# A change to a kernel

A Trainium2 kernel in Tile for eight cores. Each change is traced through the code before it is run; then its result is given, and at the end why.

## The inputs

From the reference program:

~~~python
kernel_name = 'mk_macaron_d1_jaxref_r8_a09fb3'
_drawn_inputs = setup_float32
def setup_float32(seed: int=0):
    np.random.seed(seed)
    _w = jnp.asarray
    def _L0_attn_setup():
        import jax, jax.numpy as jnp
        import numpy as np
        HIDDEN = 256
        HEADS = 16
        HEAD_DIM = HIDDEN // HEADS
        NEG = -10000000000.0
        key = jax.random.key(0)
        k1, k2, k3 = jax.random.split(key, 3)
        x = jax.random.normal(k1, (2, 256, HIDDEN), dtype=jnp.float32)
        w_qkv = jax.random.normal(k2, (HIDDEN, 3 * HIDDEN), dtype=jnp.float32) / np.sqrt(HIDDEN)
        w_out = jax.random.normal(k3, (HIDDEN, HIDDEN), dtype=jnp.float32) / np.sqrt(HIDDEN)
        return {'x': x, 'w_qkv': w_qkv, 'w_out': w_out}
    _L0_attn_in = _L0_attn_setup()
    def _L0_ffn_setup():
        import jax, jax.numpy as jnp
        import numpy as np
        B, S, H, E, I, TOPK = (1, 128, 256, 16, 128, 2)
        SCALE = 1.0
        key = jax.random.key(0)
        k0, k1, k2, k3 = jax.random.split(key, 4)
        hidden_states = jax.random.normal(k0, (B, S, H), dtype=jnp.float32)
        gate_w = jax.random.normal(k1, (E, H), dtype=jnp.float32) * 0.02
        gate_up_proj = jax.random.normal(k2, (E, H, 2 * I), dtype=jnp.float32) / np.sqrt(H)
        down_proj = jax.random.normal(k3, (E, I, H), dtype=jnp.float32) / np.sqrt(I)
        return {'hidden_states': hidden_states, 'gate_w': gate_w, 'gate_up_proj': gate_up_proj, 'down_proj': down_proj}
    _L0_ffn_in = _L0_ffn_setup()
    _d = {'L0_attn_x': _L0_attn_in['x'], 'L0_attn_w_qkv': _L0_attn_in['w_qkv'], 'L0_attn_w_out': _L0_attn_in['w_out'], 'L0_ffn_gate_w': _L0_ffn_in['gate_w'], 'L0_ffn_gate_up_proj': _L0_ffn_in['gate_up_proj'], 'L0_ffn_down_proj': _L0_ffn_in['down_proj']}
    _x0 = _d['L0_attn_x']
    _d['L0_attn_x'] = jax.random.normal(jax.random.fold_in(jax.random.key(0), 1), (16, 256, 256), dtype=_x0.dtype)
    del _x0
    return _d
def setup_float32(seed=0):
    import zlib
    import numpy as np
    out = dict(_drawn_inputs(seed))
    spreads = {}
    factors = {}
    for name, (base, spread) in spreads.items():
        noise = np.random.default_rng([zlib.crc32(name.encode()), seed]).standard_normal(out[name].shape)
        drawn = base * np.exp(spread * noise) if base else spread * noise
        out[name] = jnp.asarray(drawn.astype(out[name].dtype))
    for name, factor in factors.items():
        out[name] = (out[name] * factor).astype(out[name].dtype)
    return out
def setup_inputs():
    return {k: jnp.asarray(v).astype(jnp.bfloat16) for k, v in setup_float32(0).items()}
~~~

## The kernel

This version passes the check below.

~~~python
import numpy as np
import ml_dtypes
import concourse.bass as bass
from concourse import mybir
from concourse.bass import MemoryType
from concourse.libnrt import PhysicalAddress, get_dma_mask_from_physical, logical_to_physical_core_id
BF = mybir.dt.bfloat16
F32 = mybir.dt.float32
U16 = mybir.dt.uint16
ALU = mybir.AluOpType
ACT = mybir.ActivationFunctionType
P = 128
EPS = 1e-5
LO = 1e-20
NW0 = 16
HI = 1e30
ENG = (mybir.EngineType.PE, mybir.EngineType.Activation, mybir.EngineType.DVE)
def input_shard_spec():
    return {"L0_attn_x": (("core_a", "core_b", "hbm"), None, None)}
def _consts():
    c = np.zeros((P, 128 + 32 + 128 + 128 + 128), np.float32)
    c[:, 0:128] = np.eye(P)
    for t in range(P):
        c[t, 128 + (127 - t) // 4] = 16.0 ** ((127 - t) % 4)
    c[:, 160:288] = 1.0
    blk = (np.arange(P) // 32) % 2
    c[:, 288:416] = (blk == 0)[None, :]
    c[:, 416:544] = (blk == 1)[None, :]
    m = np.zeros((P, 2), np.float32)
    m[:, 0] = (np.arange(P) // 16) % 2 == 0
    m[:, 1] = (np.arange(P) // 16) % 2 == 1
    return c.astype(ml_dtypes.bfloat16), m
def kernel(tc, ins, outs):
    nc = tc.nc
    x_d = ins["L0_attn_x"]
    wqkv_d = ins["L0_attn_w_qkv"]
    wout_d = ins["L0_attn_w_out"]
    gw_d = ins["L0_ffn_gate_w"]
    gup_d = ins["L0_ffn_gate_up_proj"]
    dn_d = ins["L0_ffn_down_proj"]
    out_d = outs[0]
    cb, cm = _consts()
    cb_d = nc.inline_tensor(cb, name="kconst_bf")
    cm_d = nc.inline_tensor(cm, name="kconst_f32")
    from contextlib import ExitStack
    with ExitStack() as es:
        W = es.enter_context(tc.tile_pool(name="w", bufs=1))
        A = es.enter_context(tc.tile_pool(name="act", bufs=1))
        T = es.enter_context(tc.tile_pool(name="tmp", bufs=2))
        PS = es.enter_context(tc.tile_pool(name="ps", bufs=2, space=MemoryType.PSUM))
        block = es.enter_context(ExitStack())
        block.enter_context(tc.block(schedule_with_timeline_sim=True))
        cur = [0]
        def tmp(shape, dt, name):
            return T.tile(shape, dt, name=f"{name}_{cur[0]}")
        def ps(shape, dt, name):
            return PS.tile(shape, dt, name=name, tag=f"ps{cur[0]}")
        wmb = [PS.tile([P, 512], F32, name="wm", tag="sc", bufs=4)]
        def warm(src, n):
            w = src.shape[1]
            with tc.high_priority(offset=-4000):
                for _ in range(n):
                    nc.tensor.matmul(wmb[0][:, 0:w], src[:, 0:128], src, start=True, stop=True)
        x0 = A.tile([P, 4, 256], BF, name="x0")
        xv = x_d.rearrange("s (tt p) h -> p (s tt) h", p=P)
        nc.sync.dma_start(out=x0[:, 0:2, :], in_=xv[:, 0:2, :])
        cst = W.tile([P, 544], BF, name="cst")
        nc.scalar.dma_start(out=cst[:], in_=cb_d[:, :])
        gwn = W.tile([16, 256], BF, name="gwn")
        nc.scalar.dma_start(out=gwn[:], in_=gw_d[:, :])
        nc.sync.dma_start(out=x0[:, 2:4, :], in_=xv[:, 2:4, :])
        msk = W.tile([P, 2], F32, name="msk")
        nc.scalar.dma_start(out=msk[:], in_=cm_d[:, :])
        gv = gup_d.rearrange("(a b) (g q) n -> a g b (q n)", a=4, g=32)
        wgh = [W.tile([P, 4, 1024], BF, name=f"wg{h}") for h in range(2)]
        for h in range(2):
            for a in range(4):
                nc.sync.dma_start(out=wgh[h][32 * a : 32 * a + 32], in_=gv[a, :, :, 1024 * h : 1024 * h + 1024])
        wg = [wgh[q // 4][:, :, (q % 4) * 256 : (q % 4 + 1) * 256] for q in range(8)]
        wdt = W.tile([P, 4, 1024], BF, name="wd")
        dv = dn_d.rearrange("(a b) (g q) n -> a g b (q n)", a=4, g=32)
        for a in range(4):
            nc.sync.dma_start(out=wdt[32 * a : 32 * a + 32], in_=dv[a])
        wd = [wdt[:, :, q * 256 : (q + 1) * 256] for q in range(4)]
        wqkv = W.tile([P, 2, 768], BF, name="wqkv")
        nc.sync.dma_start(out=wqkv[:], in_=wqkv_d.rearrange("(c p) n -> p c n", p=P))
        wout = W.tile([P, 2, 256], BF, name="wout")
        nc.sync.dma_start(out=wout[:], in_=wout_d.rearrange("(c p) n -> p c n", p=P))
        wz = W.tile([P, 256], BF, name="wz")
        nc.vector.memset(wz[:].bitcast(F32), 0.0)
        warm(wz[:], NW0)
        ident = cst[:, 0:128]
        msel = cst[:, 128:160]
        ones = cst[:, 160:288]
        selk = [cst[:, 288:416], cst[:, 416:544]]
        cmask = W.tile([P, 2, 256], F32, name="cmask")
        nc.gpsimd.memset(cmask[:], 0.0)
        nc.gpsimd.affine_select(
            out=cmask[:], in_=cmask[:], pattern=[[128, 2], [-1, 256]], compare_op=ALU.is_ge,
            fill=-1e30, base=0, channel_multiplier=1,
        )
        idf = W.tile([P, P], F32, name="idf")
        tri = W.tile([P, 2, 128], BF, name="tri")
        nc.gpsimd.memset(tri[:], 1.0)
        nc.gpsimd.affine_select(
            out=tri[:], in_=tri[:], pattern=[[0, 2], [1, 128]], compare_op=ALU.is_ge,
            fill=0.0, base=0, channel_multiplier=-1,
        )
        mhalf = W.tile([P, 4], F32, name="mhalf")
        nc.gpsimd.memset(mhalf[:], -0.5)
        mone = W.tile([P, 1], F32, name="mone")
        nc.gpsimd.memset(mone[:], -1.0)
        nc.gpsimd.tensor_copy(idf[:], ident)
        xz = [[[A.tile([P, 2, 128], BF, name=f"xz{s}_{t}_{j}") for j in range(4)] for t in range(2)] for s in range(2)]
        iz = [[[A.tile([P, 2, 128], BF, name=f"iz{s}_{t}_{h}") for h in range(2)] for t in range(2)] for s in range(2)]
        va = [A.tile([P, 2, 16, 17], BF, name=f"va{s}") for s in range(2)]
        def zero(eng, t):
            eng.memset(t[:].rearrange("p a b -> p (a b)").bitcast(F32), 0.0)
        for s in range(2):
            for t in range(2):
                for j in range(4):
                    zero(nc.gpsimd if s or t else nc.vector, xz[s][t][j])
        for s in range(2):
            for t in range(2):
                for h in range(2):
                    zero(nc.gpsimd, iz[s][t][h])
            nc.gpsimd.memset(va[s][:, :, :, 16:17], 1.0)
        cur[0] = 1
        gT_ps = ps([P, 2, 16], BF, "gT_ps")
        for c in range(2):
            nc.tensor.transpose(gT_ps[:, c, :], gwn[:, c * 128 : (c + 1) * 128], ident[0:16, 0:16])
        g1 = W.tile([P, 2, 16], BF, name="g1")
        nc.vector.tensor_copy(g1[:], gT_ps[:])
        gm_ps = ps([P, 16], F32, "gm_ps")
        for c in range(2):
            nc.tensor.matmul(gm_ps[:], ones, g1[:, c, :], start=(c == 0), stop=(c == 1))
        gsum = W.tile([P, 16], F32, name="gsum")
        nc.vector.tensor_scalar(gsum[:], gm_ps[:], -1.0, None, op0=ALU.mult)
        g1f = W.tile([P, 2, 16], F32, name="g1f")
        nc.gpsimd.tensor_copy(g1f[:], g1[:])
        def after(inst, prev):
            tc.add_manual_dep(
                inst.ins, prev.ins.name,
                mybir.DependencyInfo(mybir.DependencyClass.NoSync, mybir.DependencyReason.DATA),
                reason="one accumulation group open per PSUM bank",
            )
        def stats(x, mv):
            st = tmp([P, 6], F32, name="st")
            nc.vector.bn_stats(st[:], x)
            nc.vector.bn_aggr(mv, st[:])
        def rstd(mv, n, name):
            rs = tmp([P, n], F32, name=name)
            nc.gpsimd.tensor_scalar(rs[:], mv, EPS, 1.0, op0=ALU.add, op1=ALU.mult)
            nc.gpsimd.tensor_tensor(rs[:], rs[:], mhalf[:, 0:n], op=ALU.pow)
            return rs
        def transposes(tp, src, idn):
            for tt in range(len(src)):
                for c in range(2):
                    r = nc.tensor.transpose(
                        tp[:, c, tt * 128 : (tt + 1) * 128], src[tt][:, c * 128 : (c + 1) * 128], idn
                    )
            return r
        last_gu = [None]
        def ffn(s, x, raw, half_outer, done):
            tags, hr, cw, gu = [None] * 2, [None] * 2, [None] * 2, [None] * 2
            z, i_z = xz[s], iz[s]
            def prepare(tt):
                pre = ps([P, 512], F32, f"pre{tt}")
                tp = pre[:, 384:512].bitcast(BF).rearrange("p (c t) -> p c t", c=2)
                bank = PS.tile([P, 512], F32, name="rt", tag="sc", bufs=4)
                if raw:
                    xr_ps = bank[:, 0:128].bitcast(BF).rearrange("p (c t) -> p c t", c=2)
                else:
                    xr_ps = pre[:, 0:256].rearrange("p (c t) -> p c t", c=2)
                lg = bank[:, 384:400]
                tg = bank[:, 400:496]
                xdt = BF if raw else F32
                transposes(xr_ps, [x[tt]], ident if raw else idf[:])
                xr = tmp([P, 2, 128], xdt, name="xr" if raw else "xrf")
                nc.scalar.copy(xr[:], xr_ps)
                if raw:
                    warm(xr[:].rearrange("p a b -> p (a b)"), 3)
                mv = tmp([P, 2], F32, name="mv")
                xc = tmp([P, 256], BF, name="xc")
                stats(x[tt], mv[:])
                nc.vector.tensor_scalar(
                    xc[:].rearrange("p (q g) -> p q g", q=8), x[tt].rearrange("p (g q) -> p q g", q=8),
                    mv[:, 0:1], None, op0=ALU.subtract,
                )
                if raw or s == 0:
                    warm(xc[:], 3)
                transposes(tp, [xc[:]], ident)
                for j in range(4):
                    sl = slice(32 * j, 32 * j + 32)
                    zz = z[tt][j][sl]
                    if tt == 0:
                        nc.vector.tensor_copy(zz, tp[sl])
                    else:
                        nc.scalar.copy(zz, tp[sl])
                mm = [(c, (g1 if raw else g1f)[:, c, :]) for c in range(2)]
                for n, (c, g) in enumerate(mm):
                    nc.tensor.matmul(lg, xr[:, c, :], g, start=(n == 0), stop=(n == len(mm) - 1))
                mx = tmp([P, 8], F32, name="mx")
                ix = tmp([P, 8], U16, name="ix")
                ls = tmp([P, 16], F32, name="ls")
                nc.vector.scalar_tensor_tensor(ls[:], gsum[:], mv[:, 0:1], lg, op0=ALU.mult, op1=ALU.add)
                nc.vector.max(mx[:], ls[:])
                nc.vector.max_index(ix[:], mx[:], ls[:])
                tr = tmp([P, 2, 32], BF, name="tr")
                nc.vector.tensor_tensor(
                    tr[:], ix[:, 0:2].unsqueeze(2).to_broadcast([P, 2, 32]),
                    msel.unsqueeze(1).to_broadcast([P, 2, 32]), op=ALU.mult,
                )
                nc.tensor.matmul(tg[:, 0:64], ones, tr[:].rearrange("p b c -> p (b c)"), start=True, stop=True)
                for k in range(2):
                    nc.tensor.matmul(tg[:, 64:96], selk[k], tr[:, k, :], start=(k == 0), stop=(k == 1))
                tags[tt] = tmp([P, 96], U16, name="tags")
                nc.vector.tensor_copy(tags[tt][:], tg)
                if raw or s == 0:
                    warm(z[tt][0][:, 0, :], 5)
                rs = rstd(mv[:, 1:2], 1, "rsf")
                hr[tt] = tmp([P, 1], F32, name="hr")
                r2 = tmp([P, 1], F32, name="r2")
                nc.gpsimd.tensor_scalar(hr[tt][:], rs[:], 0.5, 1.0, op0=ALU.mult, op1=ALU.mult)
                nc.gpsimd.tensor_tensor(r2[:], hr[tt][:], hr[tt][:], op=ALU.mult)
                nrs = tmp([P, 1], F32, name="nrs")
                nc.gpsimd.tensor_scalar(nrs[:], rs[:], -1.0, 1.0, op0=ALU.mult, op1=ALU.mult)
                p = tmp([P, 2], F32, name="p")
                nc.scalar.activation(p[:], mx[:, 0:2], ACT.Exp, scale=nrs[:])
                nc.gpsimd.tensor_scalar(p[:], p[:], 1.0, 1.6e38, op0=ALU.add, op1=ALU.min)
                cs = tmp([P, 1], F32, name="cs")
                nc.gpsimd.tensor_tensor(cs[:], p[:, 0:1], p[:, 1:2], op=ALU.add)
                nc.gpsimd.tensor_tensor(cs[:], cs[:], mone[:], op=ALU.pow)
                cw[tt] = tmp([P, 2], F32, name="cw")
                nc.gpsimd.tensor_scalar(cw[tt][:], p[:], cs[:], r2[:], op0=ALU.mult, op1=ALU.mult)
            def split(tt):
                return not raw and s == 1 and tt == 1
            def part(tt, k):
                return gu[tt][k] if split(tt) else gu[tt][:, k, :]
            def gate_up(tt, k, qs):
                for q in qs:
                    r = nc.tensor.matmul_sparse(
                        part(tt, k), z[tt][q % 4][:, q // 4, :],
                        tags[tt][:, k * 32 : (k + 1) * 32], wg[q],
                        start=(q == 0 and (k == 0 or split(tt))), stop=(q == 7 and (k == 1 or split(tt))),
                    )
                    if raw and s == 1 and q == 0:
                        after(r, last_gu[0])
                last_gu[0] = r
            def expert_mid(tt):
                inter = tmp([P, 4, 2, 32], BF, name="inter")
                th = tmp([P, 2, 128], F32, name="th")
                for k in range(2) if split(tt) else [None]:
                    t, g = (th[:], gu[tt][:, :, 0:128]) if k is None else (th[:, k, :], gu[tt][k][:, 0:128])
                    nc.scalar.activation(t, g, ACT.Tanh, scale=hr[tt][:])
                    nc.vector.scalar_tensor_tensor(t, t, 1.0, g, op0=ALU.add, op1=ALU.mult)
                for k in range(2):
                    nc.vector.scalar_tensor_tensor(
                        inter[:, :, k, :], th[:, k, :].rearrange("p (g q) -> p q g", q=4),
                        cw[tt][:, 1 - k : 2 - k], part(tt, k)[:, 128:256].rearrange("p (g q) -> p q g", q=4),
                        op0=ALU.mult, op1=ALU.mult,
                    )
                if raw or s == 0:
                    warm(inter[:].rearrange("p a b c -> p (a b c)"), 3)
                return inter
            def down(tt, inter):
                iy = ps([P, 512], F32, "iy")
                itp = iy[:, 0:128].bitcast(BF).rearrange("p (a b) -> p a b", a=2)
                y = iy[:, 256:512]
                for qq in range(2):
                    nc.tensor.transpose(
                        itp[:, qq, :], inter[:, 2 * qq : 2 * qq + 2, :, :].rearrange("p a b c -> p (a b c)"), ident
                    )
                cp = nc.scalar.copy if tt == 0 else nc.vector.tensor_copy
                cp(i_z[tt][0][0:64], itp[0:64])
                cp(i_z[tt][1][64:128], itp[64:128])
                for q in range(4):
                    nc.tensor.matmul_sparse(
                        y, i_z[tt][q % 2][:, q // 2, :], tags[tt][:, 64:96], wd[q],
                        start=(q == 0), stop=(q == 3),
                    )
                done(tt, y)
            for tt in range(2):
                prepare(tt)
            yield
            for tt in range(2):
                gu[tt] = ps([P, 2, 256], F32, f"gu{tt}")
                if split(tt):
                    other = PS.tile([P, 512], F32, name="gu1k", tag="sc", bufs=4)
                    gu[tt] = (gu[tt][:, 0, :], other[:, 0:256])
            for qs in [range(0, 4), range(4, 8)] if half_outer else [range(8)]:
                for tt in range(2):
                    for k in range(2):
                        gate_up(tt, k, qs)
            yield
            mid = [expert_mid(tt) for tt in range(2)]
            for tt in range(2):
                down(tt, mid[tt])
            yield
        def attn_in(s, x):
            mv = tmp([P, 2, 2], F32, name="mva")
            xn = tmp([P, 2, 256], BF, name="xn")
            for tt in range(2):
                stats(x[:, tt, :], mv[:, tt, :])
            rs = [rstd(mv[:, tt, 1:2], 1, "rs") for tt in range(2)]
            for tt in range(2):
                nc.vector.tensor_scalar(
                    xn[:, tt, :], x[:, tt, :], mv[:, tt, 0:1], rs[tt][:],
                    op0=ALU.subtract, op1=ALU.mult,
                )
            tp = ps([P, 2, 256], BF, "xT")
            transposes(tp, [xn[:, 0, :], xn[:, 1, :]], ident)
            xt = tmp([P, 2, 256], BF, name="xt")
            (nc.scalar.copy if s == 0 else nc.vector.tensor_copy)(xt[:], tp[:])
            yield
            qT = tmp([P, 2, 2, 256], BF, name="qT")
            kT = tmp([P, 2, 256], BF, name="kT")
            for m in range(2):
                qk = ps([P, 2, 256], F32, "qk")
                for n, off in enumerate((256, 0)):
                    for c in range(2):
                        nc.tensor.matmul(
                            qk[:, n, :], wqkv[:, c, off + m * 128 : off + (m + 1) * 128], xt[:, c, :],
                            start=(c == 0), stop=(c == 1),
                        )
                nc.scalar.copy(kT[:, m, :], qk[:, 0, :])
                nc.vector.tensor_scalar(qT[:, 0, m, :], qk[:, 1, :], msk[:, 0:1], None, op0=ALU.mult)
                nc.scalar.activation(qT[:, 1, m, :], qk[:, 1, :], ACT.Copy, scale=msk[:, 1:2])
            def values():
                pv = ps([P, 2, 256], F32, "pv")
                for tt in range(2):
                    for c in range(2):
                        nc.tensor.matmul(
                            pv[:, tt, :], xt[:, c, tt * 128 : (tt + 1) * 128], wqkv[:, c, 512:768],
                            start=(c == 0), stop=(c == 1),
                        )
                nc.vector.tensor_copy(
                    va[s][:, :, :, 0:16], pv[:].rearrange("p t (h d) -> p t h d", h=16)
                )
            yield qT, kT, values
        def attn(s, x, qT, kT, values):
            heads = [(m, b, a) for m in range(2) for b in range(2) for a in range(4)]
            scores = [None] * 16
            pt = [tmp([P, 384], BF, name=f"pt{i}") for i in range(16)]
            for i, (m, b, a) in enumerate(heads):
                sc = PS.tile([P, 512], F32, name="sc", tag="sc", bufs=4)
                sl = slice(32 * a, 32 * a + 32)
                nc.tensor.matmul(
                    sc[:, 0:256], kT[sl, m, 0:128], qT[sl, b, m, :], start=True, stop=True,
                    tile_position=(32 * a, 0),
                )
                scores[i] = nc.tensor.matmul(
                    sc[:, 256:384], kT[sl, m, 128:256], qT[sl, b, m, 128:256],
                    start=True, stop=True, tile_position=(32 * a, 0),
                )
                if i == 3:
                    values()
                nc.scalar.activation(pt[i][:], sc[:, 0:384], ACT.Exp, scale=0.25)
                v3 = pt[i][:].rearrange("p (x n) -> p x n", n=128)[:, 0:3:2, :]
                if i % 4 == 0:
                    nc.vector.tensor_tensor(v3, v3, tri[:], op=ALU.mult)
                else:
                    nc.gpsimd.affine_select(
                        out=v3, in_=v3, pattern=[[0, 2], [1, 128]], compare_op=ALU.is_ge,
                        fill=0.0, base=0, channel_multiplier=-1,
                    )
            yield
            xo = A.tile([P, 2, 256], F32, name=f"x2_{s}")
            l = tmp([P, 2, 16], F32, name="l")
            def combine(guard):
                o = tmp([P, 2, 256], BF, name="o")
                pos = [ps([P, 16, 17], F32, f"po{tt}") for tt in range(2)]
                for i, (m, b, a) in enumerate(heads):
                    hd = m * 8 + a * 2 + b
                    r = nc.tensor.matmul(
                        pos[0][:, hd, :], pt[i][:, 0:128], va[s][:, 0, hd, :], start=True, stop=True
                    )
                    if guard:
                        after(r, scores[15])
                    for n, c in enumerate((128, 256)):
                        nc.tensor.matmul(
                            pos[1][:, hd, :], pt[i][:, c : c + 128], va[s][:, n, hd, :], start=(n == 0), stop=(n == 1)
                        )
                for tt in range(2):
                    po = pos[tt]
                    rc = tmp([P, 16, 1], F32, name="rc")
                    nc.vector.reciprocal(rc[:], po[:, :, 16:17])
                    if guard:
                        nc.vector.tensor_copy(l[:, tt, :], po[:, :, 16])
                    nc.vector.tensor_tensor(
                        o[:, tt, :].rearrange("p (h d) -> p h d", h=16), po[:, :, 0:16],
                        rc[:].to_broadcast([P, 16, 16]), op=ALU.mult,
                    )
                return o
            def project(o):
                ob = ps([P, 512], F32, "ob")
                otp = ob[:, 0:256].bitcast(BF).rearrange("p (c t) -> p c t", c=2)
                transposes(otp, [o[:, 0, :], o[:, 1, :]], ident)
                oT = tmp([P, 2, 256], BF, name="oT")
                nc.vector.tensor_copy(oT[:], otp)
                pr = ps([P, 2, 256], F32, "pr")
                for tt in range(2):
                    for c in range(2):
                        nc.tensor.matmul(
                            pr[:, tt, :], oT[:, c, tt * 128 : (tt + 1) * 128], wout[:, c, :],
                            start=(c == 0), stop=(c == 1),
                        )
                for tt in range(2):
                    nc.vector.tensor_tensor(xo[:, tt, :], pr[:, tt, :], x[:, tt, :], op=ALU.add)
            o = combine(True)
            lc = tmp([P, 2, 16], F32, name="lc")
            bad = tmp([P, 32], BF, name="bad")
            nc.vector.tensor_scalar(lc[:], l[:], LO, HI, op0=ALU.max, op1=ALU.min)
            nc.vector.tensor_tensor(
                bad[:], lc[:].rearrange("p a b -> p (a b)"), l[:].rearrange("p a b -> p (a b)"), op=ALU.not_equal
            )
            bp = ps([P, 32], F32, "bp")
            nc.tensor.matmul(bp[0:1, :], ones[:, 0:1], bad[:], start=True, stop=True)
            bi = tmp([P, 1], F32, name="bi")
            bu = tmp([P, 1], mybir.dt.int32, name="bu")
            nc.vector.reduce_sum(bi[0:1, :], bp[0:1, :], axis=mybir.AxisListType.X)
            nc.vector.tensor_copy(bu[0:1, :], bi[0:1, :])
            rv = nc.values_load(bu[0:1, 0:1], engines=ENG, min_val=0, max_val=4096)
            project(o)
            with tc.If(rv > 0):
                for i, (m, b, a) in enumerate(heads):
                    sl = slice(32 * a, 32 * a + 32)
                    sq = ps([P, 2, 256], F32, "sq")
                    for tt in range(2):
                        nc.tensor.matmul(
                            sq[:, tt, :], qT[sl, b, m, tt * 128 : (tt + 1) * 128], kT[sl, m, :],
                            start=True, stop=True, tile_position=(32 * a, 0),
                        )
                    sm = tmp([P, 2, 256], F32, name="sm")
                    nm = tmp([P, 2], F32, name="nm")
                    nc.vector.tensor_tensor(sm[:], sq[:], cmask[:], op=ALU.add)
                    nc.vector.reduce_max(nm[:], sm[:], axis=mybir.AxisListType.X)
                    nc.vector.tensor_scalar(nm[:], nm[:], -0.25, None, op0=ALU.mult)
                    pn = tmp([P, 2, 256], BF, name="pn")
                    for tt in range(2):
                        nc.scalar.activation(pn[:, tt, :], sm[:, tt, :], ACT.Exp, scale=0.25, bias=nm[:, tt : tt + 1])
                    pT = ps([P, 384], BF, "pT")
                    nc.tensor.transpose(pT[:, 0:128], pn[:, 0, 0:128], ident)
                    nc.tensor.transpose(pT[:, 128:256], pn[:, 1, 0:128], ident)
                    nc.tensor.transpose(pT[:, 256:384], pn[:, 1, 128:256], ident)
                    nc.vector.tensor_copy(pt[i][:], pT[:])
                project(combine(False))
            yield xo
        mine = [A.tile([P, 256], BF, name=f"mine{i}") for i in range(4)]
        def ffn1(s):
            cur[0] = s
            x1 = A.tile([P, 2, 256], F32, name=f"x1_{s}")
            xs = [x0[:, 2 * s + tt, :] for tt in range(2)]
            return x1, ffn(
                s, xs, True, True, lambda tt, y: nc.vector.tensor_tensor(x1[:, tt, :], y, xs[tt], op=ALU.add)
            )
        def ffn2(s, x2):
            cur[0] = s
            xs = [x2[:, tt, :] for tt in range(2)]
            return ffn(
                s, xs, False, False,
                lambda tt, y: nc.vector.tensor_tensor(mine[2 * s + tt][:], y, xs[tt], op=ALU.add),
            )
        def step(s, g):
            cur[0] = s
            return next(g)
        x1a, f1a = ffn1(0)
        x1b, f1b = ffn1(1)
        for i in (0, 1, 0, 0):
            step(i, (f1a, f1b)[i])
        ia = attn_in(0, x1a)
        step(0, ia)
        qka = step(0, ia)
        step(1, f1b)
        step(1, f1b)
        with tc.high_priority(offset=3000):
            ib = attn_in(1, x1b)
            step(1, ib)
        aa = attn(0, x1a, *qka)
        step(0, aa)
        qkb = step(1, ib)
        x2a = step(0, aa)
        ab = attn(1, x1b, *qkb)
        step(1, ab)
        wmb[0] = PS.tile([P, 512], F32, name="wm2", tag="sc", bufs=4)
        x2b = step(1, ab)
        fa = ffn2(0, x2a)
        step(0, fa)
        fb = ffn2(1, x2b)
        step(1, fb)
        step(0, fa)
        step(0, fa)
        step(1, fb)
        step(1, fb)
        block.close()
        every = [A.tile([P, 7, 256], BF, name=f"every{i}") for i in range(4)]
        ov = out_d.rearrange("(r s) (tt p) h -> s tt p r h", s=2, p=P)
        with tc.collective(
            replica_groups=[list(range(8))], shared_outs=[e[:] for e in every], sems=4
        ) as cc:
            for arm in tc.SwitchCoreId([mybir.EngineType.Pool, mybir.EngineType.SP]):
                rank = arm.logical % 8
                node = arm.node_id_4
                phys = [
                    logical_to_physical_core_id(arm.logical - rank + r, node, trn_type="TRN2") for r in range(8)
                ]
                masks = [get_dma_mask_from_physical(p, phys[0]) for p in phys]
                if rank:
                    pa = PhysicalAddress.from_phys(phys[0], node_id=node)
                    for i in range(4):
                        cc.remote_dma(
                            every[i][:, rank - 1, :], mine[i][:], remote_sem=cc.sems[i], pid=pa.pnc,
                            routing_id=pa.rid, dma_engine_mask=masks[rank],
                        )
                else:
                    cc.wait_entry_barrier(synchronizes=[e[:] for e in every])
                    for i in range(4):
                        nc.sync.dma_start(out=ov[i // 2, i % 2][:, 0:1, :], in_=mine[i][:].unsqueeze(1))
                        cc.wait_inc(cc.sems[i], sum(m.bit_count() for m in masks[1:]), acquire=[every[i][:]])
                        nc.sync.dma_start(out=ov[i // 2, i % 2][:, 1:8, :], in_=every[i][:])
~~~

## The check

Each version is built for the chip and then run in the instruction-level simulator with its race detector on. The run must end, and the outputs must be finite and agree with the reference within bounds. A version can fail by a data race, a semaphore race, a deadlock, NaN or inf, wrong values, a read of memory that it has not written, or a refusal by the build. The simulator fills memory that was never written with NaN and refuses most reads of bytes that still belong to an earlier tile. Tile gives a tile its slot at its first write; tiles of one tag take their slots in the order in which the code first writes them, while other ready work may be reordered; a deadlock over slots is found when the kernel is built.

## Change 1, to the kernel above

~~~diff
--- before.py
+++ after.py
@@ -366,7 +366,7 @@
                     )
             yield
             xo = A.tile([P, 2, 256], F32, name=f"x2_{s}")
-            l = tmp([P, 2, 16], F32, name="l")
+            rc = tmp([P, 2, 16], F32, name="rc")
             def combine(guard):
                 o = tmp([P, 2, 256], BF, name="o")
                 pos = [ps([P, 16, 17], F32, f"po{tt}") for tt in range(2)]
@@ -383,13 +383,10 @@
                         )
                 for tt in range(2):
                     po = pos[tt]
-                    rc = tmp([P, 16, 1], F32, name="rc")
-                    nc.vector.reciprocal(rc[:], po[:, :, 16:17])
-                    if guard:
-                        nc.vector.tensor_copy(l[:, tt, :], po[:, :, 16])
+                    nc.vector.reciprocal(rc[:, tt, :], po[:, :, 16])
                     nc.vector.tensor_tensor(
                         o[:, tt, :].rearrange("p (h d) -> p h d", h=16), po[:, :, 0:16],
-                        rc[:].to_broadcast([P, 16, 16]), op=ALU.mult,
+                        rc[:, tt, :].unsqueeze(2).to_broadcast([P, 16, 16]), op=ALU.mult,
                     )
                 return o
             def project(o):
@@ -409,17 +406,17 @@
                     nc.vector.tensor_tensor(xo[:, tt, :], pr[:, tt, :], x[:, tt, :], op=ALU.add)
             o = combine(True)
             lc = tmp([P, 2, 16], F32, name="lc")
-            bad = tmp([P, 32], BF, name="bad")
-            nc.vector.tensor_scalar(lc[:], l[:], LO, HI, op0=ALU.max, op1=ALU.min)
-            nc.vector.tensor_tensor(
-                bad[:], lc[:].rearrange("p a b -> p (a b)"), l[:].rearrange("p a b -> p (a b)"), op=ALU.not_equal
+            good = tmp([P, 32], BF, name="good")
+            nc.gpsimd.tensor_scalar(lc[:], rc[:], 1 / HI, 1 / LO, op0=ALU.max, op1=ALU.min)
+            nc.gpsimd.tensor_tensor(
+                good[:], lc[:].rearrange("p a b -> p (a b)"), rc[:].rearrange("p a b -> p (a b)"), op=ALU.is_equal
             )
             bp = ps([P, 32], F32, "bp")
-            nc.tensor.matmul(bp[0:1, :], ones[:, 0:1], bad[:], start=True, stop=True)
+            nc.tensor.matmul(bp[0:1, :], ones[:, 0:1], good[:], start=True, stop=True)
             bi = tmp([P, 1], F32, name="bi")
             bu = tmp([P, 1], mybir.dt.int32, name="bu")
             nc.vector.reduce_sum(bi[0:1, :], bp[0:1, :], axis=mybir.AxisListType.X)
-            nc.vector.tensor_copy(bu[0:1, :], bi[0:1, :])
+            nc.vector.tensor_scalar(bu[0:1, :], bi[0:1, :], -1.0, 32.0 * P, op0=ALU.mult, op1=ALU.add)
             rv = nc.values_load(bu[0:1, 0:1], engines=ENG, min_val=0, max_val=4096)
             project(o)
             with tc.If(rv > 0):
~~~

### Trace

**Step 1. The hunks.**
(a) `l` goes; `rc = tmp([P, 2, 16], F32, name="rc")` is now made once per `attn`, outside `combine`. Tag `rc_0` or `rc_1` in pool `T`, two buffers.
(b) In `combine`, the per-`tt` `rc` tile and the guarded copy into `l` go. The reciprocal writes `rc[:, tt, :]` from `po[:, :, 16]`, and the multiply broadcasts `rc[:, tt, :].unsqueeze(2)`.
(c) `bad` becomes `good`; the clamp and compare move from `nc.vector` to `nc.gpsimd`, read `rc`, use bounds `1 / HI` and `1 / LO`, and test `is_equal`.
(d) The matmul into `bp` takes `good`.
(e) The copy into `bu` becomes a `tensor_scalar` with -1.0 and `32.0 * P`.

**Step 2. Names and scopes.** `combine` no longer assigns `rc`, so inside it `rc` is the variable of `attn`, assigned before `combine` is defined or called. A search for `l` after the change finds no reader left: `lc` is computed from `rc`. `good` is written in full, [P, 32], before the matmul reads it. Names resolve.

**Step 3. Shapes in `combine`.** `po` is [P, 16, 17]; `po[:, :, 16]` is [P, 16] with a step of 17 elements, and the removed copy read that same view. The destination `rc[:, 0, :]` is [P, 16] at bytes 0 to 63 and `rc[:, 1, :]` is bytes 64 to 127. `unsqueeze(2)` gives [P, 16, 1], broadcast to [P, 16, 16], matching `po[:, :, 0:16]` and the rearranged `o[:, tt, :]`. Element (h, d) is divided by the sum of head h, as before. The multiply has one PSUM tensor, `po`, and one SBUF tensor, `rc`, which keeps the Trainium skill's PSUM rule that a Vector instruction takes at most one tensor input from PSUM.

**Step 4. Is `rc` complete before the guard reads it?** `combine(True)` runs its last loop for `tt` = 0 and 1, so both halves, 32 values, are written in all 128 partitions. Then `lc` reads `rc[:]`. The writer is Vector and the reader is GpSimd; both are accesses to a tracked tile, so a semaphore wait is generated from the write. No unwritten byte is read.

**Step 5. Are the operands legal on GpSimd?** `rc`, `lc` and `good` are all SBUF tiles from `T`. The Trainium skill's PSUM page forbids GpSimd any PSUM operand; the only PSUM source, `po`, is read by Vector, and `good` reaches `bp` through TensorE. Immediates 1e-30 and 1e20 are normal fp32 numbers. `tensor_scalar` with `min` and `tensor_tensor` already run on this engine in the FFN part. New here are `max`, `is_equal` and a bf16 result from fp32 inputs. The skill does not list comparison support on this engine op by op; the printed lines hold nothing that refuses it, and elementwise work is described as slower there, not as illegal. This remains the least certain point.

**Step 6. Pool to Pool through `lc`.** `lc` is written by one Pool instruction and read by the next. Each Q7 core serves its own 16 partitions, and both instructions run on partitions 0 to 127 with no shift, so core k reads what core k wrote; the tracked dependency on `lc` adds a wait anyway.

**Step 7. The arithmetic of the guard.** In a normal run a row sum l lies in a modest positive range: scores are scaled by 0.25 over 16 dimensions of normalized data. For l = 1, `rc` = 1 and the clamp returns 1; for l = 200, `rc` = 0.005 and the clamp returns it bit for bit. Then `good` = 1.0 everywhere. The matmul with `ones[:, 0:1]` gives 128 in each of 32 columns of `bp[0]`; the sum is 4096. `bu` = -1 × 4096 + 4096 = 0, exact in fp32 and exact as int32. `rv` = 0, inside `min_val=0, max_val=4096`, and the branch is skipped.
The ends: l = 0 gives inf, clamped to 1e20, unequal; l = inf gives 0, clamped to 1e-30, unequal. If all 4096 were bad the value is 4096, still in bounds. The sense is inverted twice, `is_equal` and 4096 minus the count, so the branch keeps its meaning.

**Step 8. Does the `If` now overwrite `rc` too early?** `combine(False)` writes `rc[:, tt, :]` on Vector, while the guard's readers are on Pool, which is absent from `ENG`. Would that write race with the clamp or compare? `rv` comes from `bu`, which comes from `bi`, `bp`, and `good`; `good` is the compare's result, so entry to the branch follows both Pool reads. The tracked write-after-read gives the same order. The first `o` multiply also read `rc`, and it sits on the same Vector queue with a tracked dependency. Pool needs no place in `ENG`, as the branch body has instructions only on TensorE, ScalarE and Vector.

**Step 9. Slots.** Tag `rc_0` now has one tile where it had up to four; `l_0` is gone and `good_0` replaces `bad_0`. Each is 128 bytes or less per partition, so space does not grow. The PSUM order in tag `ps0` is `po0`, `po1`, `bp`, `ob`, `pr`, unchanged. `bp` waits for `po0`, whose last reader is the `tt` = 0 multiply; nothing about that waits for `bp`. `bp` is freed by the `reduce_sum`, which now follows two Pool instructions; those depend only on `rc`. Could Pool's queue hold an earlier instruction that needs a later `ps0` slot? The scheduler issues ready work, and the `affine_select` calls of the other sequence depend on `pt` from the `sc` tag, not on `bp`. No cycle forms.

**Step 10. Removed waits.** The copy into `l` was an extra reader of `po`. The reciprocal and the multiply still read each `po`, so release of its bank still follows the last real read.

**Step 11. Weighing.** The riskiest new access is the Vector write of `rc` inside the `If` against Pool's guard reads; the chain from `good` through `bp`, `bi`, `bu` and `rv` closes it. The residual doubt is the support for `is_equal` with a bf16 output on GpSimd. No fault was found in values, ordering or slots, so the version is expected to pass.

Verdict before the run: it passes the check (chance of passing: 87 in 100).

### Result

The version was refused by the build.

~~~text
AssertionError: tensor_tensor on nc.gpsimd: is_equal with in0 dt.float32, in1 dt.float32 and out dt.bfloat16 has no Pool-engine datapath: with a floating-point out the Pool engine runs only pow, or add, subtract and mult on floating-point inputs (neuron-cc: NCC_IBIR766 "the Pool engine only supports pow/add/subtract/mult for float TensorTensor", or NCC_IXCG966 / NCC_IXCG083 when in0 is a 32- or 64-bit integer); use nc.vector.tensor_tensor
~~~

## Trying a fix

Step 5 and step 11 left the Pool support for `is_equal` open and then accepted it. The message settles it: a `tensor_tensor` on `nc.gpsimd` with `is_equal`, in0 and in1 float32 and out bfloat16 has no Pool datapath, because with a floating-point out Pool runs only pow, add, subtract and mult. The inputs are `lc` and `rc`, both F32, and the out is `good`, BF, so the line that moved the compare from `nc.vector` to `nc.gpsimd` is the fault. A repair can compute the same flags on an engine that has this `tensor_tensor` comparison. Vector ran `not_equal` on the same types before. A Pool `subtract` would still need a test against zero. The other printed Pool `tensor_tensor` calls use only add, mult and pow, so they stay.

~~~diff
--- before.py
+++ after.py
@@ -409,5 +409,5 @@
             good = tmp([P, 32], BF, name="good")
             nc.gpsimd.tensor_scalar(lc[:], rc[:], 1 / HI, 1 / LO, op0=ALU.max, op1=ALU.min)
-            nc.gpsimd.tensor_tensor(
+            nc.vector.tensor_tensor(
                 good[:], lc[:].rearrange("p a b -> p (a b)"), rc[:].rearrange("p a b -> p (a b)"), op=ALU.is_equal
             )
~~~

The compare now runs on Vector, and `lc` passes from Pool to Vector through a tracked tile, so a wait is generated. The flags still sum to 4096 and `bu` becomes 0. No tile or slot is added. The remaining risk is the clamp left on Pool, whose `max` with `min` is new there and could be refused after this fault; `min` already runs on Pool, so a pass is more likely. Chance of passing: 88 in 100.

The patched version passed the check.

The run confirms that the build takes the compare on `nc.vector` and that the clamp with `ALU.max` and `ALU.min` may stay on `nc.gpsimd`; the patched version was not run on a chip. The patch cures the fault, since the refused instruction is gone. It gives up the compare's move to Pool, half of the guard work moved there, and adds a handover of `lc` from Pool to Vector. The run skips the `If` body when `rv` is 0, as the trace computes, so it does not test that body.

## Why change 1 failed

The rule that decides the case comes from the build's message: what Pool runs in a `tensor_tensor` depends on the operation together with the dtypes, and comparison into a floating-point output is outside its set. Before the change, the guard's compare stood on Vector, which kept these lines clear of that rule. Values, slots and order of events play no part.

On a chip. The build refuses this version, so no program exists and nothing reaches a chip.

The trace in hindsight. Step 5 went wrong. It named `is_equal` with a bf16 result as new on Pool, then rested on "the printed lines hold nothing that refuses it". That rests a step on the absence of a rule, and it treats acceptance of an instruction as acceptance of each of its operations.

The printed code gave a warning. Every Pool `tensor_tensor` in the passing kernel uses `ALU.pow`, `ALU.mult` or `ALU.add`, while the compare stood on Vector. `affine_select` with `compare_op=ALU.is_ge` is a different instruction and is no precedent for this one. Step 11 kept the doubt as its residue but still forecast a pass.

The other new Pool line, `tensor_scalar` with `ALU.max` and `ALU.min`, stays in the patched version, which passed, so the same doubt in step 5 about `max` was unfounded for the build. The count of 4096 and the zero in `bu` from step 7 hold, and the order in step 8 still follows from `good` through `bp`, `bi`, `bu` and `rv`.

To carry over. When an elementwise instruction moves from `nc.vector` to `nc.gpsimd`, check the operation together with its input and output dtypes against what Pool supports for that instruction: by the message, a floating-point-output `tensor_tensor` there has only `pow`, or `add`, `subtract` and `mult` on floating-point inputs.
